# A change to a kernel

A Trainium2 kernel in raw Bass. Each change is traced through the code before it is run; then its result is given, and at the end why.

## The inputs

From the reference program:

~~~python
kernel_name = 'mk_adaln_d1_jaxref_r8_edb1f9'
~~~

The reference program's inputs, by name, type and shape:

~~~text
L0_attn_x: float32 [1, 2048, 256]
L0_attn_A_log: float32 [256, 16]
L0_attn_D_param: float32 [256]
L0_attn_x_proj_w: float32 [160, 256]
L0_attn_dt_proj_w: float32 [256, 128]
L0_attn_dt_proj_b: float32 [256]
L0_ffn_gate_w: float32 [704, 256]
L0_ffn_up_w: float32 [704, 256]
L0_ffn_down_w: float32 [256, 704]
L0_ffn_gate_s: float32 [704]
L0_ffn_up_s: float32 [704]
L0_ffn_down_s: float32 [256]
L0_c: float32 [1, 256]
L0_wmod: float32 [256, 1536]
~~~

## The kernel

This version passes the check below. Parts that the changes do not touch are left out, as marked.

~~~python
import concourse.bass as bass
import concourse.mybir as mybir
from contextlib import ExitStack
F32 = mybir.dt.float32
F32R = mybir.dt.float32r
I32 = mybir.dt.int32
ALU = mybir.AluOpType
ACT = mybir.ActivationFunctionType
P = 128
T = 2048
D = 256
HALVES = D // P
N = 16
R = 128
INTER = 704
FULL = INTER // P
REST = INTER - FULL * P
EPS = 1e-5
CHUNK = [512, 512, 512, 512]
NCH = len(CHUNK)
TOK0 = [sum(CHUNK[:c]) for c in range(NCH)]
NBLK = [s // P for s in CHUNK]
BLK0 = [t // P for t in TOK0]
NPAIR = [b // 2 for b in NBLK]
PAIR0 = [b // 2 for b in BLK0]
UNITS = NCH * N
COL_ALOG = 0
COL_D = COL_ALOG + HALVES * N
COL_DTB = COL_D + HALVES
COL_GS = COL_DTB + HALVES
COL_US = COL_GS + FULL + 1
COL_C = COL_US + FULL
NPACK = COL_C + HALVES
POOL_C = [1, 3, 5, 7, 9, 11, 13]
DVE_C = [n for n in range(N) if n not in POOL_C]
CGROUPS = [POOL_C[i:i + 2] for i in range(0, len(POOL_C), 2)]
PLAN = {
# ... lines 38 to 61 left out
        (-4, "C 0"), (0, "C 1"), (4, "C 2"), (8, "C 3"),
    ],
}
SECOND_LATER = 2
FIRST = {
    "vector": [
        (0, "F st0"), (0, "F st1"), (0, "F agg"), (0, "F nmr"), (1, "S xpT"), (4, "S mod"), (4, "S W"), (7, "F clo"),
        (8, "F delta0"), (8, "F delta1"), (18, "S mod2"), (19, "S gb"), (20, "S equal"), (22, "S wb"), (31, "S same"),
    ],
    "gpsimd": [
        (6, "F u"), (23, "S down"),
    ],
    "scalar": [
        (0, "F rstd"), (0, "F xn0"), (0, "F xn1"), (3, "F hmod0"), (3, "F hmod1"),
        (5, "F abs0"), (5, "F abs1"), (5, "F exp0"), (5, "F exp1"), (6, "F bc"), (6, "F zb0"), (6, "F zb1"), (7, "F ln0"), (7, "F ln1"), (7, "F chi"),
        (18, "S hi0"), (20, "S hi1"), (22, "S same0"), (23, "S same1"), (26, "S down0"), (27, "S down1"),
        (28, "S down2"), (29, "S down3"), (30, "S down4"), (31, "S down5"),
    ],
    "tensor": [
        (0, "S warm"), (0, "S warm"), (0, "S xpT"), (0, "S warm"), (0, "S W"), (1, "S mod"), (2, "F xT"),
        (2, "S warm"), (3, "F z"), (4, "F bc"), (5, "F sp"), (18, "S mod2"), (18, "S gb"), (21, "S wb"), (30, "S same"),
    ],
    "sync": [
        (1, "S wmod"), (1, "S x"), (6, "F bc"), (11, "S ffn"), (12, "S down"),
    ],
}
FINAL = {
    "vector": [
        (0.5, "K x2"), (1, "K st0"), (1, "K st1"), (1, "K agg"), (1, "K nmr"), (2, "K lo0"), (2, "K lo1"), (4, "K hdn0"),
        (6, "K hdn5"), (6, "K hdn1"), (7, "K hdn2"), (8, "K hdn3"), (9, "K hdn4"), (9, "K out0"),
# ... lines 92 to 107 left out
SIDE = 3
RING_DECAY = 2
BANKS = SIDE + 1 + RING_DECAY
PLACE = {
    "F xT": (2, 0), "F z": (2, 0), "F bc": 1, "F sp": (2, 2), "K h2T": (2, 0),
    "K gate0": 0, "K gate1": 1, "K gate2": 0, "K gate3": 1, "K gate4": 0, "K mixed": 2,
    "K up0": 1, "K up1": 0, "K up2": 2, "K up3": 0, "K up4": 1, "K down": (1, 1),
    "S xpT": 2, "S W": 2, "S mod2": 1, "S gb": 1, "S wb": 1, "S same": 1,
}
PLACE_FINAL = {
    "K h2T": (0, 2), "K gate0": 3, "K up0": 4, "K mixed": 5, "K gate1": 0, "K up1": 2,
    "K gate2": 3, "K up2": 4, "K gate3": 1, "K up3": 0, "K gate4": 2, "K up4": 3, "K down": (5, 4),
}
PLACE_FIRST = {"F xT": (0, 1), "S mod": 3, "F z": (4, 5), "F bc": 2, "F sp": (0, 1)}
LEAD = 3
ADD_LAG = 3
KEEP_LAG = 1
WARM_UP = 24
KEEP_WARM = 5
RING_DRV = 12
RING_STATE = 4
GROUP = 2
RING_B = 3
RING_C = 3
FIRST_F = -1
LAST = NCH + 1
def side_tasks(engine, step, slot):
    for plan in (PLAN, FIRST, FINAL):
        for start, task in plan[engine]:
            kind, name = task.split(" ")
            for later in (0, SECOND_LATER) if kind == "F" and plan is PLAN else (0,):
                at = start + later
                if at % N != slot:
                    continue
                if plan is FIRST:
                    chunk = step - FIRST_F - at // N
                    if chunk != 0:
                        continue
                else:
                    chunk = int(step - at // N + {"F": 1, "K": -1, "B": 0, "C": 0}[kind])
                    if not 0 <= chunk < NCH or (kind, chunk) == ("F", 0) or \
                            kind == "F" and (chunk == 1) != (later > 0) or \
                            kind == "K" and (chunk == NCH - 1) != (plan is FINAL):
                        continue
                if name in ("down2", "down3", "out1", "xn1", "st1") and NBLK[chunk] < 4:
                    continue
                yield kind, name, int(chunk)
def add_slot(n):
    return min(n + ADD_LAG, N)
def adds_at(step, slot):
    for n in range(N):
        if add_slot(n) % N == slot and 0 <= step - add_slot(n) // N < NCH:
            yield step - add_slot(n) // N, n
def lagged(step, slot, lag):
    j = step * N + slot - lag
    return [divmod(j, N)] if 0 <= j < UNITS else []
def bank_uses():
    order, count = {}, [0] * BANKS
    for step in range(FIRST_F, LAST + 1):
        for slot in range(N):
            for kind, name, c in side_tasks("tensor", step, slot):
                key = f"{kind} {name}"
                place = PLACE_FINAL if kind == "K" and c == NCH - 1 else PLACE_FIRST if key in PLACE_FIRST and c == 0 \
                    else PLACE
                if key in ("F xT", "F z", "F sp", "K h2T"):
                    uses = [((key, c, h), place[key][h]) for h in range(HALVES)]
                elif name[:4] == "down":
                    blk = int(name[-1])
                    uses = [(("K down", c, blk // 2), place["K down"][blk // 2])] if blk % 2 == 0 else []
# ... lines 177 to 184 left out
def adaln_block(nc, x, wmod, pack, down_s, xprojT, dtprojT, gateT, upT, downT, out):
    USE = bank_uses()
    MAXC = max(CHUNK)
    ctx = ExitStack()
    with ctx:
        def sb(name, shape, dtype=F32):
            return ctx.enter_context(nc.sbuf_tensor(name, shape, dtype))
        def psum(name, words=512):
            return ctx.enter_context(nc.psum_tensor(name, [P, words], F32))
        def sem(name):
            return ctx.enter_context(nc.semaphore(name))
        pack_sb = sb("pack_sb", [P, NPACK])
        xproj_sb = sb("xproj_sb", [P, HALVES, R + 2 * N])
        xbc_sb = sb("xbc_sb", [P, HALVES, 2 * N])
# ... lines 199 to 203 left out
        same = sb("same", [P, HALVES])
        ones = sb("ones", [P, 1])
        needs_full = sb("needs_full", [1, 1], I32)
        down_sb = sb("down_sb", [P, FULL + 1, D])
        gbds = sb("gbds", [P, D])
        ident = sb("ident", [P, P])
        sel = sb("sel", [2 * 2 * N, N], F32R)
        A = sb("A", [P, HALVES * N])
        sigc = sb("sigc", [P, HALVES])
        silc = sb("silc", [P, HALVES])
        silc_wide = sb("silc_wide", [P, HALVES, P])
        mod = sb("mod", [P, 12])
        sgn = sb("sgn", [P, HALVES])
# ... lines 217 to 222 left out
        wb = sb("wb", [P, 2 * FULL + 1])
# ... lines 224 to 231 left out
        rstd = {k: sb(f"rstd_{k}", [P, 4]) for k in "FK"}
        nmr = {k: sb(f"nmr_{k}", [P, 4]) for k in "FK"}
        xn = {k: sb(f"xn_{k}", [P, 4, D]) for k in "FK"}
        hmod = sb("hmod", [P, 2, HALVES, MAXC])
        bc_sb = sb("bc_sb", [2 * N, MAXC])
        c_parts = sb("c_parts", [2 * 2 * N, 2, MAXC], F32R)
        splus = sb("splus", [P, HALVES, MAXC])
        delta = sb("delta", [P, 2, HALVES, MAXC])
        u = sb("u", [P, 2, HALVES, MAXC])
        brow = [sb(f"brow{i}", [P, GROUP, MAXC]) for i in range(RING_B)]
        crow = [sb(f"crow{i}", [P, GROUP, MAXC]) for i in range(RING_C)]
        drv = [sb(f"drv{i}", [P, HALVES, MAXC]) for i in range(RING_DRV)]
# ... lines 244 to 248 left out
        bc_dram = nc.dram_tensor("bc_dram", (2 * N, T), F32, kind="Internal").ap()
# ... lines 250 to 257 left out
        proj_loaded = sem("proj_loaded")
# ... lines 259 to 266 left out
        mod_steps = sem("mod_steps")
# ... lines 268 to 272 left out
        xbc_ready = sem("xbc_ready")
        side_full = [sem(f"side_full{i}") for i in range(BANKS)]
        side_free = [sem(f"side_free{i}") for i in range(BANKS)]
        decay_ready = sem("decay_ready")
        drive_ready = sem("drive_ready")
# ... lines 278 to 281 left out
        sel_ready = sem("sel_ready")
# ... lines 283 to 300 left out
        nmr_ready = {k: sem(f"nmr_ready_{k}") for k in "FK"}
        xn_ready = {k: sem(f"xn_ready_{k}") for k in "FK"}
        spabs_ready = sem("spabs_ready")
        spexp_ready = sem("spexp_ready")
        spln_ready = sem("spln_ready")
        u_ready = sem("u_ready")
        gate5_ready = sem("gate5_ready")
        silu_ready = sem("silu_ready")
        hdn5_ready = sem("hdn5_ready")
        out_stored = sem("out_stored")
        def upto_scan(c, n, h):
            return (c * N + n) * HALVES + h + 1
        def upto_drive(c, n):
            return c * N + n + 1
        def upto_added(c, n):
            return c * N + n + 1
        def upto_kept(c, n):
            j = c * N + n
            return last_kept[j % RING_STATE], 16 * (j // RING_STATE + 1)
        def upto_prod(c, n, h=HALVES - 1):
            if n in POOL_C:
                return prod_pool, c * len(POOL_C) + POOL_C.index(n) + 1
            return prod_dve, (c * len(DVE_C) + DVE_C.index(n)) * HALVES + h + 1
        def c_group(n):
            return next((g, at.index(n)) for g, at in enumerate(CGROUPS) if n in at)
        def side_bank(use):
            i, k = USE[use]
            return side[i], i, k
        def emptied(use):
            i, k = USE[use]
            return side_free[i], k + 1
        def filled(use):
            i, k = USE[use]
            return side_full[i], k + 1
# ... lines 335 to 343 left out
        def _(sp):
            def load_x(c):
                b0, b1 = BLK0[c], BLK0[c] + NBLK[c]
                sp.dma_start(resid[:, b0:b1, :], x_dram[:, b0:b1, :]).then_inc(x_loaded[c], 16)
            def load_brow(c, g):
                group = (c * N) // GROUP + g
                sp.wait_ge(bc_stored, 16 * (c + 1))
                if group >= RING_B:
                    sp.wait_ge(drive_ready, GROUP * (group - RING_B + 1))
                rows = bc_dram[g * GROUP:(g + 1) * GROUP, TOK0[c]:TOK0[c] + CHUNK[c]]
                sp.dma_start(brow[group % RING_B][:, :, 0:CHUNK[c]], rows.partition_broadcast(P))\
                  .then_inc(brow_loaded[group % RING_B], 16)
            def load_crow(c, g):
                at, group = CGROUPS[g], c * len(CGROUPS) + g
                sp.wait_ge(bc_stored, 16 * (c + 1))
                if group >= RING_C:
                    cb, gb = divmod(group - RING_C, len(CGROUPS))
                    sp.wait_ge(*upto_prod(cb, CGROUPS[gb][-1]))
                rows = bc_dram[N + at[0]:N + at[-1] + 1:2, TOK0[c]:TOK0[c] + CHUNK[c]]
                sp.dma_start(crow[group % RING_C][:, 0:len(at), 0:CHUNK[c]], rows.partition_broadcast(P))\
                  .then_inc(crow_loaded[group % RING_C], 16)
            def load_more(name):
                if name == "wmod":
# ... lines 367 to 386 left out
            def keep_last(c, n):
                sp.wait_ge(scan_done, upto_scan(c, n, HALVES - 1))
                sp.dma_start(last[:, n, :], state[(c * N + n) % RING_STATE][:, :, CHUNK[c] - 1],
                             allow_slow_non_contiguous=True).then_inc(upto_kept(c, n)[0], 16)
# ... lines 391 to 412 left out
        def _(pool):
# ... lines 414 to 419 left out
            def side_work(kind, name, c):
                nb, S = NBLK[c], CHUNK[c]
                if kind == "S":
                    pool.wait_ge(down_loaded, 48)
                    pool.wait_ge(gbds_ready, 1)
                    nc.gpsimd.tensor_tensor(down_sb[:, 0:FULL, :], down_sb[:, 0:FULL, :],
                                            gbds[:, :].unsqueeze(1).to_broadcast([P, FULL, D]),
                                            ALU.mult).then_inc(down_scaled, 1)
                    pool.wait_ge(down_scaled, 1)
                    nc.gpsimd.tensor_tensor(down_sb[REST:P, FULL, :], down_sb[REST:P, FULL, :],
                                            gbds[REST:P, :], ALU.mult).then_inc(down_scaled, 1)
                    pool.wait_ge(down_scaled, 2)
                elif name == "u":
                    for h in range(HALVES):
                        pool.wait_ge(*emptied(("F sp", c, h)))
                        pool.wait_ge(*emptied(("F xT", c, h)))
                    nc.gpsimd.tensor_tensor(u[:, c % 2, :, 0:S], delta[:, c % 2, :, 0:S], hmod[:, c % 2, :, 0:S],
                                            ALU.mult).then_inc(u_ready, 1)
            def drive(c, n):
                S, j = CHUNK[c], c * N + n
                if n == 0:
                    pool.wait_ge(u_ready, c + 1)
                if n % GROUP == 0:
                    group = j // GROUP
                    pool.wait_ge(brow_loaded[group % RING_B], 16 * (group // RING_B + 1))
                if j >= RING_DRV:
                    pool.wait_ge(added, j - RING_DRV + 1)
                b = brow[(j // GROUP) % RING_B][:, n % GROUP, 0:S]
                nc.gpsimd.tensor_tensor(drv[j % RING_DRV][:, :, 0:S], u[:, c % 2, :, 0:S],
                                        b.unsqueeze(1).to_broadcast([P, HALVES, S]),
                                        ALU.mult).then_inc(drive_ready, 1)
            def times_c(c, n):
                S, j = CHUNK[c], c * N + n
                g, m = c_group(n)
                group = c * len(CGROUPS) + g
                if m == 0:
                    pool.wait_ge(crow_loaded[group % RING_C], 16 * (group // RING_C + 1))
                row = crow[group % RING_C][:, m, 0:S]
                pool.wait_ge(scan_done, upto_scan(c, n, HALVES - 1))
                nc.gpsimd.tensor_tensor(drv[j % RING_DRV][:, :, 0:S], state[j % RING_STATE][:, :, 0:S],
                                        row.unsqueeze(1).to_broadcast([P, HALVES, S]),
                                        ALU.mult).then_inc(prod_pool, 1)
            for step in steps:
                for slot in range(N):
                    if step == 0 and slot == 0:
                        for n in range(LEAD):
                            drive(0, n)
                    for task in side_tasks("gpsimd", step, slot):
                        side_work(*task)
                    if step >= 0:
                        for c, n in lagged(step, slot, -LEAD):
                            drive(c, n)
# ... lines 472 to 475 left out
        def _(act):
# ... lines 477 to 484 left out
            def side_work(kind, name, c):
# ... lines 486 to 490 left out
                elif name[:4] == "same":
                    k = int(name[4:])
                    act.wait_ge(equal_ready, 1)
                    nc.scalar.activation(gates_flat[:, k, :], gates_flat[:, k, :], ACT.Copy,
                                         accum_out=same[:, k:k + 1]).then_inc(same_ready, 1)
                elif name == "rstd":
                    if kind == "F" and c == 0:
# ... lines 498 to 505 left out
                    q = int(name[2:])
                    act.wait_ge(nmr_ready[kind], c + 1)
                    for b in range(2 * q, 2 * q + 2):
                        ins = nc.scalar.activation(xn[kind][:, b, :], resid[:, BLK0[c] + b, :], ACT.Identity,
                                                   scale=rstd[kind][:, b:b + 1], bias=nmr[kind][:, b:b + 1])
                    ins.then_inc(xn_ready[kind], 1)
                elif name in ("hmod0", "hmod1"):
                    h = int(name[4:])
                    act.wait_ge(mod_steps, 2)
                    if c > 1:
                        act.wait_ge(u_ready, c - 1)
                        act.wait_ge(dterm_done, c - 1)
                    src, i, k = side_bank(("F xT", c, h))
                    act.wait_ge(side_full[i], k + 1)
                    nc.scalar.activation(hmod[:, c % 2, h, 0:S], src[:, 0:S], ACT.Identity,
                                         scale=gmod[:, HALVES + h:HALVES + h + 1], bias=gmod[:, h:h + 1])\
                      .then_inc(side_free[i], 1)
                elif name[:4] == "down":
                    j = int(name[4:])
# ... lines 525 to 527 left out
                    nc.scalar.activation(down_sb[rows, j, :], down_sb[rows, j, :], ACT.Copy,
                                         scale=pack_sb[rows, col:col + 1]).then_inc(down_scaled, 1)
                elif kind == "K" and name[:2] == "hi":
                    h, at = int(name[-1]), 6
                    act.wait_ge(*emptied(("S mod2", 0, 0)))
                    src, i, k = side_bank(("K h2T", c, h))
                    act.wait_ge(side_full[i], k + 1)
                    nc.scalar.activation(h2_hi[:, h, 0:S], src[:, 0:S], ACT.Copy, scale=mod[:, at + 2 + h:at + 3 + h])\
                      .then_inc(h2_hi_ready, 1)
                elif name == "bc":
                    src, i, k = side_bank(("F bc", c, 0))
                    if c:
                        act.wait_ge(bc_stored, 16 * c)
                    act.wait_ge(side_full[i], k + 1)
                    nc.scalar.activation(bc_sb[:, 0:S], src[0:2 * N, 0:S], ACT.Copy).then_inc(bc_ready, 1)
                elif name == "chi":
                    src, i, k = side_bank(("F bc", c, 0))
                    if c > 1:
                        act.wait_ge(row_ready, (c - 1) * len(DVE_C))
                    nc.scalar.activation(c_parts[0:2 * N, c % 2, 0:S], src[0:2 * N, 0:S], ACT.Copy).then_inc(chi_ready, 1)
                elif name in ("abs0", "abs1"):
                    h = int(name[3:])
                    src, i, k = side_bank(("F z", c, h))
                    act.wait_ge(side_full[i], k + 1)
                    nc.scalar.activation(splus[:, h, 0:S], src[:, 0:S], ACT.Abs,
                                         bias=pack_sb[:, COL_DTB + h:COL_DTB + h + 1]).then_inc(spabs_ready, 1)
                elif name in ("zb0", "zb1"):
                    h = int(name[2:])
                    if c > 1:
                        act.wait_ge(u_ready, c - 1)
                    src, i, k = side_bank(("F z", c, h))
                    nc.scalar.activation(delta[:, c % 2, h, 0:S], src[:, 0:S], ACT.Relu, scale=gabs[:, h:h + 1],
                                         bias=zbias[:, h:h + 1]).then_inc(side_free[i], 1)
                elif name in ("exp0", "exp1"):
                    h = int(name[3:])
                    act.wait_ge(spabs_ready, HALVES * c + h + 1)
                    nc.scalar.activation(splus[:, h, 0:S], splus[:, h, 0:S], ACT.Exp, scale=-1.0)\
                      .then_inc(spexp_ready, 1)
                elif name in ("ln0", "ln1"):
# ... lines 567 to 569 left out
                    if k:
                        act.wait_ge(side_free[i], k)
                    nc.scalar.activation(to[:, 0:S], splus[:, h, 0:S], ACT.Ln, bias=1.0).then_inc(side_full[i], 1)
                elif name[:4] == "gate":
                    j = int(name[4:])
# ... lines 575 to 601 left out
            def make_decay(c, n, h):
                S, i = CHUNK[c], upto_scan(c, n, h) - 1
                if i >= RING_DECAY:
                    act.wait_ge(scan_done, i - RING_DECAY + 1)
                nc.scalar.activation(decay[i % RING_DECAY][:, 0:S], delta[:, c % 2, h, 0:S], ACT.Exp,
                                     scale=A[:, h * N + n:h * N + n + 1]).then_inc(decay_ready, 1)
# ... lines 608 to 624 left out
        def _(dve):
            dve.wait_ge(expc_ready, 1)
            nc.vector.tensor_scalar(sigc[:, :], sigc[:, :], 1.0, None, ALU.add).then_inc(silc_steps, 1)
            dve.wait_ge(silc_steps, 1)
            nc.vector.reciprocal(sigc[:, :], sigc[:, :]).then_inc(silc_steps, 1)
# ... lines 630 to 634 left out
              .then_inc(silc_steps, 1)
            dve.wait_ge(A_exp_ready, 1)
            nc.vector.tensor_scalar(A[:, :], A[:, :], -1.0, None, ALU.mult).then_inc(A_ready, 1)
            dve.wait_ge(ident_ready, 2)
            for part in range(2):
                rows, col = slice(part * 2 * N, (part + 1) * 2 * N), part * 2 * N + N
                ins = nc.vector.tensor_copy(sel[rows, :], ident[rows, col:col + N])
            ins.then_inc(sel_ready, 1)
            def side_work(kind, name, c):
                S, nb = CHUNK[c], NBLK[c]
                if name in ("st0", "st1"):
                    if kind == "F":
                        dve.wait_ge(x_loaded[c], 16)
# ... lines 648 to 653 left out
                elif name == "agg":
                    dve.wait_ge(stats_ready[kind], PAIR0[c] + NPAIR[c])
                    for b in range(nb):
                        ins = nc.vector.bn_aggr(meanvar[kind][:, b, :], stats[kind][:, b, :])
# ... lines 658 to 668 left out
                elif name == "clo":
                    src, i, k = side_bank(("F bc", c, 0))
                    dve.wait_ge(chi_ready, c + 1)
                    nc.vector.tensor_tensor(c_parts[2 * N:4 * N, c % 2, 0:S], src[0:2 * N, 0:S],
                                            c_parts[0:2 * N, c % 2, 0:S].bitcast(F32), ALU.subtract)\
                      .then_inc(side_free[i], 1)
                elif name in ("delta0", "delta1"):
                    h = int(name[5:])
                    src, i, k = side_bank(("F sp", c, h))
                    dve.wait_ge(side_full[i], k + 1)
                    nc.vector.scalar_tensor_tensor(delta[:, c % 2, h, 0:S], src[:, 0:S], gabs[:, h:h + 1],
                                                   delta[:, c % 2, h, 0:S], ALU.mult, ALU.add)\
                      .then_inc(side_free[i], 1)
                elif name in ("lo0", "lo1"):
                    h = int(name[2:])
                    dve.wait_ge(h2_hi_ready, HALVES * c + h + 1)
                    src, i, k = side_bank(("K h2T", c, h))
                    nc.vector.scalar_tensor_tensor(h2_lo[:, h, 0:S], src[:, 0:S], mod[:, 8 + h:9 + h],
                                                   h2_hi[:, h, 0:S].bitcast(F32), ALU.mult, ALU.subtract)\
                      .then_inc(side_free[i], 1)
                elif name == "hdn5":
                    src, i, k = side_bank(("K mixed", c, 0))
# ... lines 691 to 694 left out
                    nc.vector.scalar_tensor_tensor(g, src[REST:P, 0:S], wb[REST:P, 2 * FULL:2 * FULL + 1], g,
                                                   ALU.add, ALU.mult).then_inc(side_free[i], 1)
                elif name[:3] == "hdn":
                    j = int(name[3:])
# ... lines 699 to 706 left out
                elif name[:3] == "out":
                    q = int(name[3:])
                    src, i, k = side_bank(("K down", c, q))
                    dve.wait_ge(side_full[i], k + 1)
                    b = BLK0[c] + 2 * q
                    nc.vector.tensor_tensor(resid[:, b:b + 2, :], resid[:, b:b + 2, :],
                                            src[:, :].rearrange("p (b d) -> p b d", b=2), ALU.add)\
                      .then_inc(side_free[i], 1)
            def times_c(c, n, h):
                S, j = CHUNK[c], c * N + n
                if h == 0:
                    dve.wait_ge(row_ready, c * len(DVE_C) + DVE_C.index(n) + 1)
                dve.wait_ge(scan_done, upto_scan(c, n, h))
                nc.vector.tensor_tensor(drv[j % RING_DRV][:, h, 0:S], state[j % RING_STATE][:, h, 0:S],
                                        rows_ps[:, 0:S], ALU.mult).then_inc(prod_dve, 1)
            def scan(c, n, h):
                S, i, j = CHUNK[c], upto_scan(c, n, h) - 1, c * N + n
                dve.wait_ge(decay_ready, i + 1)
                if h == 0:
                    dve.wait_ge(drive_ready, upto_drive(c, n))
                    if c:
                        dve.wait_ge(*upto_kept(c - 1, n))
                    if j >= RING_STATE:
                        cb, nb_ = divmod(j - RING_STATE, N)
                        if nb_ in POOL_C:
                            dve.wait_ge(*upto_prod(cb, nb_))
                        if cb < NCH - 1:
                            dve.wait_ge(*upto_kept(cb, nb_))
                before = last[:, n, h:h + 1] if c else 0.0
                nc.vector.tensor_tensor_scan(state[j % RING_STATE][:, h, 0:S], decay[i % RING_DECAY][:, 0:S],
                                             drv[j % RING_DRV][:, h, 0:S], before,
                                             ALU.mult, ALU.add).then_inc(scan_done, 1)
            clamp_count = [0]
            def clamp_gate(sign, to, gate, use=None):
                def link(ins):
                    clamp_count[0] += 1
                    ins.then_inc(clamp_steps, 1)
                    dve.wait_ge(clamp_steps, clamp_count[0])
# ... lines 745 to 753 left out
            def setup(name):
# ... lines 755 to 765 left out
                elif name == "wb":
# ... lines 767 to 771 left out
                    nc.vector.tensor_copy(wb[REST:P, 2 * FULL:], src[REST:P, 2 * FULL:2 * FULL + 1])
                    nc.vector.tensor_copy(wb[:, FULL:2 * FULL], src[:, FULL:2 * FULL]).then_inc(side_free[i], 1)
                    dve.wait_ge(side_free[i], k + 1)
                elif name == "mod":
                    src, i, k = side_bank(("S mod", 0, 0))
                    dve.wait_ge(side_full[i], k + 1)
                    nc.vector.tensor_copy(mod[:, 0:6], src[:, 0:6]).then_inc(side_free[i], 1)
                    dve.wait_ge(side_free[i], k + 1)
                    nc.vector.tensor_scalar(mod[:, 2:4], mod[:, 2:4], 1.0, None, ALU.add).then_inc(mod_steps, 1)
                    clamp_gate(sgn, ga, mod[:, 4:6])
                    dve.wait_ge(mod_steps, 1)
                    nc.vector.tensor_tensor(gmod[:, 0:HALVES], sgn[:, :], mod[:, 0:2], ALU.mult)
                    nc.vector.tensor_tensor(gabs[:, :], sgn[:, :], ga[:, :], ALU.mult)
                    nc.vector.tensor_tensor(gmod[:, HALVES:], sgn[:, :], mod[:, 2:4], ALU.mult)\
                      .then_inc(mod_steps, 1)
                    dve.wait_ge(mod_steps, 2)
                    nc.vector.reciprocal(rga[:, :], gabs[:, :])
                    nc.vector.tensor_tensor(Dg[:, :], gabs[:, :], pack_sb[:, COL_D:COL_D + HALVES], ALU.mult)\
                      .then_inc(Dg_ready, 1)
                    nc.vector.tensor_tensor(zbias[:, :], gabs[:, :], pack_sb[:, COL_DTB:COL_DTB + HALVES], ALU.mult)\
                      .then_inc(mod_steps, 1)
                    dve.wait_ge(proj_loaded, 32)
                    for k in range(HALVES):
                        ins = nc.vector.tensor_scalar(xbc_sb[:, k, :], xproj_sb[:, k, R:R + 2 * N], sgn[:, k:k + 1], None,
                                                      ALU.mult)
                    ins.then_inc(xbc_ready, 1)
                    dve.wait_ge(Dg_ready, 1)
                    for h in range(HALVES):
                        ins = nc.vector.tensor_scalar(diag_D[:, h, :], ident[:, :], Dg[:, h:h + 1], None, ALU.mult)
                    ins.then_inc(diag_ready, 1)
                    dve.wait_ge(A_ready, 1)
                    for h in range(HALVES):
                        nc.vector.tensor_scalar(A[:, h * N:(h + 1) * N], A[:, h * N:(h + 1) * N], rga[:, h:h + 1], None,
                                                ALU.mult).then_inc(A_ready, 1)
                elif name == "mod2":
                    src, i, k = side_bank(("S mod2", 0, 0))
                    dve.wait_ge(side_full[i], k + 1)
                    nc.vector.tensor_copy(mod[:, 6:8], src[:, 0:2])
                    nc.vector.tensor_scalar(mod[:, 8:10], src[:, 2:4], 1.0, None, ALU.add)\
                      .then_inc(side_free[i], 1)
                elif name == "gb":
                    src, i, k = side_bank(("S gb", 0, 0))
                    dve.wait_ge(side_full[i], k + 1)
                    clamp_gate(row_sgn, row_abs, src[:, 0:D], ("S gb", 0, 0))
                    dve.wait_ge(down_loaded, 48)
# ... lines 817 to 842 left out
        def _(pe):
            def take(use):
                to, i, k = side_bank(use)
                if k:
                    pe.wait_ge(side_free[i], k)
                if i >= SIDE and use[0][0] == "K":
                    pe.wait_ge(scan_done, UNITS * HALVES)
                    pe.wait_ge(prod_dve, NCH * len(DVE_C) * HALVES)
                return to, side_full[i]
# ... lines 852 to 854 left out
            def setup(name):
# ... lines 856 to 860 left out
                if name in ("mod", "mod2"):
                    pe.wait_ge(silc_steps, 3)
                    pe.wait_ge(wmod_loaded if name == "mod" else wmod2_loaded, 16)
                    first, cols = (0, 6) if name == "mod" else (6, 4)
                    for col in range(cols):
# ... lines 866 to 869 left out
                elif name == "gb":
                    pe.wait_ge(silc_steps, 4)
                    pe.wait_ge(wmod2_loaded, 16)
                    for k in range(HALVES):
                        ins = nc.tensor.matmul(to[:, 0:D], silc_wide[:, k, :], wmod_sb[:, k, 5 * D:6 * D],
                                               start=k == 0, stop=k == HALVES - 1)
                elif name == "xpT":
                    pe.wait_ge(proj_loaded, 32)
                    for k in range(HALVES):
                        ins = nc.tensor.transpose(to[:, k * P:(k + 1) * P], xproj_sb[:, k, 0:R], ident[:, :])
                elif name == "W":
                    pe.wait_ge(*emptied(("S xpT", 0, 0)))
                    pe.wait_ge(proj_loaded, 32)
                    for k in range(HALVES):
                        ins = nc.tensor.matmul(to[:, k * D:(k + 1) * D], xprojN[:, k * P:(k + 1) * P], dtproj_sb[:, :],
                                               start=True, stop=True)
                elif name == "wb":
                    pe.wait_ge(ffn_loaded, 64)
                    pe.wait_ge(*emptied(("S mod2", 0, 0)))
                    for j in range(2 * FULL + 1):
                        for k in range(HALVES):
# ... lines 891 to 899 left out
            def product(use, S, M, weights, data):
                to, full = take(use)
                for k in range(HALVES):
                    ins = nc.tensor.matmul(to[0:M, 0:S], weights(k), data(k), start=k == 0, stop=k == HALVES - 1)
                ins.then_inc(full, 1)
            def side_work(kind, name, c, full_weights):
# ... lines 906 to 908 left out
                elif name in ("xT", "h2T"):
                    if c == 0:
                        pe.wait_ge(ident_ready, 2)
                    pe.wait_ge(xn_ready[kind], PAIR0[c] + NPAIR[c])
                    for h in range(HALVES):
                        to, full = take((f"{kind} {name}", c, h))
                        for b in range(nb):
                            ins = nc.tensor.transpose(to[:, b * P:(b + 1) * P],
                                                      xn[kind][:, b, h * P:(h + 1) * P], ident[:, :])
                        ins.then_inc(full, 1)
                elif name == "bc":
                    pe.wait_ge(xbc_ready, 1)
                    product(("F bc", c, 0), S, 2 * N, lambda k: xbc_sb[:, k, :], lambda k: hmod[:, c % 2, k, 0:S])
                elif name == "z":
                    pe.wait_ge(*emptied(("S W", 0, 0)))
                    for h in range(HALVES):
                        pe.wait_ge(*emptied(("F xT", c, h)))
                    for h in range(HALVES):
                        product(("F z", c, h), S, P, lambda k: W_sb[:, k, h * P:(h + 1) * P],
# ... lines 928 to 979 left out
            def hdn5_of(c):
                return emptied(("K mixed", c, 0))
            def spread_row(c, n):
                S, before = CHUNK[c], (c * len(DVE_C) + DVE_C.index(n)) * HALVES
                if n == DVE_C[0]:
                    pe.wait_ge(*emptied(("F bc", c, 0)))
                if c == 0 and n == DVE_C[0]:
                    pe.wait_ge(sel_ready, 1)
                if before:
                    pe.wait_ge(prod_dve, before)
                nc.tensor.matmul(rows_ps[:, 0:S], sel[:, n:n + 1].to_broadcast([2 * 2 * N, P]), c_parts[:, c % 2, 0:S],
                                 start=True, stop=True).then_inc(row_ready, 1)
            def add_dterm(c):
                pe.wait_ge(diag_ready, 1)
                for h in range(HALVES):
                    pe.wait_ge(*emptied(("F xT", c, h)))
                if c:
                    pe.wait_ge(x2_ready, c)
                for b in range(NBLK[c]):
                    for h in range(HALVES):
                        ins = nc.tensor.matmul(sums[:, b * D + h * P:b * D + (h + 1) * P],
                                               hmod[:, c % 2, h, b * P:(b + 1) * P], diag_D[:, h, :],
                                               start=b % 2 == 0 and h == 0, stop=False)
                ins.then_inc(dterm_done, 1)
            def add_state(c, n):
                j = c * N + n
                if n == 0:
                    add_dterm(c)
                pe.wait_ge(*upto_prod(c, n))
                of = drv[j % RING_DRV]
                for b in range(NBLK[c]):
                    for h in range(HALVES):
                        ins = nc.tensor.matmul(sums[:, b * D + h * P:b * D + (h + 1) * P],
                                               of[:, h, b * P:(b + 1) * P], ident[:, :], is_transpose=True,
                                               start=False, stop=n == N - 1 and b % 2 == 1 and h == HALVES - 1)
                ins.then_inc(added, 1)
            def run_step(step, full_weights):
                for n in range(N):
                    spread = 0 <= step < NCH and n in DVE_C
                    follows = (n - 1) % N in DVE_C
                    if spread and not follows:
                        spread_row(step, n)
                    for task in side_tasks("tensor", step, n):
                        side_work(*task, full_weights)
                    if spread and follows:
                        spread_row(step, n)
                    for c, m in adds_at(step, n):
                        add_state(c, m)
# ... lines 1028 to 1037 left out
def kernel(L0_attn_x, L0_attn_A_log, L0_attn_D_param, L0_attn_x_proj_w, L0_attn_dt_proj_w, L0_attn_dt_proj_b,
# ... lines 1039 to 1042 left out
    def cols(v):
        return np.asarray(v).reshape(-1, P).T
# ... lines 1045 to 1065 left out
    args = [nc.dram_tensor(f"in_{k}", v.shape, mybir.dt.from_np(v.dtype), kind="ExternalInput").ap()
            for k, v in arrays.items()]
    out = nc.dram_tensor("out_0", (T, D), F32, kind="ExternalOutput").ap()
# ... lines 1069 to 1072 left out
~~~

## The check

Each version is built for the chip and then run in the instruction-level simulator with its race detector on. The run must end, and the outputs must be finite and agree with the reference within bounds. A version can fail by a data race, a semaphore race, a deadlock, NaN or inf, wrong values, a read of memory that it has not written, or a refusal by the build. The simulator fills memory that was never written with NaN and refuses most reads of bytes that still belong to an earlier tile.

## Change 1, to the kernel above

~~~diff
--- before.py
+++ after.py
@@ -65,24 +65,45 @@
 SECOND_LATER = 2
 FIRST = {
     "vector": [
-        (0, "F st0"), (0, "F st1"), (0, "F agg"), (0, "F nmr"), (1, "S xpT"), (4, "S mod"), (4, "S W"), (7, "F clo"),
-        (8, "F delta0"), (8, "F delta1"), (18, "S mod2"), (19, "S gb"), (20, "S equal"), (22, "S wb"), (31, "S same"),
+        (0, "F st0"), (0, "F st1"), (0, "F agg"), (0, "F nmr"), (1, "S xpT"), (4, "S mod"), (4, "S W"), (5, "S diag"),
+        (6, "F clo"), (8, "F delta0"), (8, "F u0"), (8, "F drive0"), (9, "F delta1"), (9, "F u1"), (9, "F drive1"),
+        (18, "S mod2"), (19, "S gb"), (22, "S wb"), (24, "S equal"), (31, "S same"),
     ],
     "gpsimd": [
-        (6, "F u"), (23, "S down"),
+        (25, "S down"),
     ],
     "scalar": [
-        (0, "F rstd"), (0, "F xn0"), (0, "F xn1"), (3, "F hmod0"), (3, "F hmod1"),
-        (5, "F abs0"), (5, "F abs1"), (5, "F exp0"), (5, "F exp1"), (6, "F bc"), (6, "F zb0"), (6, "F zb1"), (7, "F ln0"), (7, "F ln1"), (7, "F chi"),
-        (18, "S hi0"), (20, "S hi1"), (22, "S same0"), (23, "S same1"), (26, "S down0"), (27, "S down1"),
+        (0, "F rstd"), (0, "F xn0"), (0, "F xn1"), (3, "F hmod0"), (3, "F hmod1"), (4, "F bc"), (4, "F chi"),
+        (5, "F abs0"), (5, "F exp0"), (6, "F ln0"), (6, "F zb0"), (6, "F abs1"), (6, "F exp1"), (7, "F ln1"), (7, "F zb1"),
+        (21, "S hi0"), (23, "S hi1"), (25.5, "S same0"), (26.5, "S same1"), (27, "S down0"), (27.5, "S down1"),
         (28, "S down2"), (29, "S down3"), (30, "S down4"), (31, "S down5"),
     ],
     "tensor": [
-        (0, "S warm"), (0, "S warm"), (0, "S xpT"), (0, "S warm"), (0, "S W"), (1, "S mod"), (2, "F xT"),
-        (2, "S warm"), (3, "F z"), (4, "F bc"), (5, "F sp"), (18, "S mod2"), (18, "S gb"), (21, "S wb"), (30, "S same"),
+        (0, "S warm"), (0, "S warm"), (0, "S xpT"), (0, "S mod"), (1, "S W"), (2, "F xT"),
+        (2, "F bc"), (3, "F z"), (5, "F sp"), (5, "S brow"), (18, "S mod2"), (18, "S gb"), (21, "S wb"), (30, "S same"),
     ],
     "sync": [
-        (1, "S wmod"), (1, "S x"), (6, "F bc"), (11, "S ffn"), (12, "S down"),
+        (1, "S wmod"), (1, "S x"), (1, "S ffn"), (6, "F bc"), (12, "S down"),
+    ],
+}
+CLOSING = {
+    "vector": [
+        (1.5, "K x2"), (1.5, "K st0"), (2, "K st1"), (2, "K agg"), (3.5, "K nmr"), (6.5, "K lo0"), (7, "K lo1"),
+        (13, "K hdn5"), (13.5, "K hdn0"), (14, "K hdn1"), (15, "K hdn2"), (15, "K hdn3"), (15.5, "K hdn4"),
+        (18, "K out0"), (18, "K out1"),
+    ],
+    "gpsimd": [],
+    "scalar": [
+        (3, "K rstd"), (4.5, "K xn0"), (5, "K xn1"), (6, "K hi0"), (6.5, "K hi1"), (8.5, "K gate0"), (8.5, "K gate1"),
+        (9.5, "K gate2"), (10.5, "K gate3"), (10.5, "K gate4"), (11.5, "K mixed"), (12, "K silu"),
+    ],
+    "tensor": [
+        (5, "K h2T"), (7, "K gate0"), (7, "K gate1"), (8, "K gate2"), (9, "K gate3"), (9, "K gate4"), (10, "K mixed"),
+        (11, "K up0"), (12, "K up1"), (14, "K up2"), (14, "K up3"), (15, "K up4"),
+        (17, "K down0"), (17, "K down1"), (17, "K down2"), (17, "K down3"),
+    ],
+    "sync": [
+        (18, "K out0"), (19, "K out1"),
     ],
 }
 FINAL = {
@@ -112,10 +133,14 @@
     "F xT": (2, 0), "F z": (2, 0), "F bc": 1, "F sp": (2, 2), "K h2T": (2, 0),
     "K gate0": 0, "K gate1": 1, "K gate2": 0, "K gate3": 1, "K gate4": 0, "K mixed": 2,
     "K up0": 1, "K up1": 0, "K up2": 2, "K up3": 0, "K up4": 1, "K down": (1, 1),
-    "S xpT": 2, "S W": 2, "S mod2": 1, "S gb": 1, "S wb": 1, "S same": 1,
+    "S xpT": 2, "S W": 2, "S brow": 2, "S mod2": 1, "S gb": 1, "S wb": 1, "S same": 1,
+}
+PLACE_CLOSING = {
+    "K h2T": (0, 1), "K gate0": 2, "K gate1": 0, "K gate2": 1, "K gate3": 2, "K gate4": 0, "K mixed": 1,
+    "K up0": 2, "K up1": 0, "K up2": 1, "K up3": 2, "K up4": 0, "K down": (1, 2),
 }
 PLACE_FINAL = {
-    "K h2T": (0, 2), "K gate0": 3, "K up0": 4, "K mixed": 5, "K gate1": 0, "K up1": 2,
+    "K h2T": (0, 1), "K gate0": 3, "K up0": 4, "K mixed": 5, "K gate1": 0, "K up1": 2,
     "K gate2": 3, "K up2": 4, "K gate3": 1, "K up3": 0, "K gate4": 2, "K up4": 3, "K down": (5, 4),
 }
 PLACE_FIRST = {"F xT": (0, 1), "S mod": 3, "F z": (4, 5), "F bc": 2, "F sp": (0, 1)}
@@ -131,8 +156,10 @@
 RING_C = 3
 FIRST_F = -1
 LAST = NCH + 1
+def finish(chunk):
+    return FINAL if chunk == NCH - 1 else CLOSING if chunk == NCH - 2 else PLAN
 def side_tasks(engine, step, slot):
-    for plan in (PLAN, FIRST, FINAL):
+    for plan in (PLAN, FIRST, CLOSING, FINAL):
         for start, task in plan[engine]:
             kind, name = task.split(" ")
             for later in (0, SECOND_LATER) if kind == "F" and plan is PLAN else (0,):
@@ -147,7 +174,7 @@
                     chunk = int(step - at // N + {"F": 1, "K": -1, "B": 0, "C": 0}[kind])
                     if not 0 <= chunk < NCH or (kind, chunk) == ("F", 0) or \
                             kind == "F" and (chunk == 1) != (later > 0) or \
-                            kind == "K" and (chunk == NCH - 1) != (plan is FINAL):
+                            kind == "K" and plan is not finish(chunk):
                         continue
                 if name in ("down2", "down3", "out1", "xn1", "st1") and NBLK[chunk] < 4:
                     continue
@@ -167,7 +194,8 @@
         for slot in range(N):
             for kind, name, c in side_tasks("tensor", step, slot):
                 key = f"{kind} {name}"
-                place = PLACE_FINAL if kind == "K" and c == NCH - 1 else PLACE_FIRST if key in PLACE_FIRST and c == 0 \
+                place = PLACE_FINAL if kind == "K" and c == NCH - 1 else \
+                    PLACE_CLOSING if kind == "K" and c == NCH - 2 else PLACE_FIRST if key in PLACE_FIRST and c == 0 \
                     else PLACE
                 if key in ("F xT", "F z", "F sp", "K h2T"):
                     uses = [((key, c, h), place[key][h]) for h in range(HALVES)]
@@ -207,7 +235,7 @@
         down_sb = sb("down_sb", [P, FULL + 1, D])
         gbds = sb("gbds", [P, D])
         ident = sb("ident", [P, P])
-        sel = sb("sel", [2 * 2 * N, N], F32R)
+        sel = sb("sel", [2 * 2 * N, N + 1], F32R)
         A = sb("A", [P, HALVES * N])
         sigc = sb("sigc", [P, HALVES])
         silc = sb("silc", [P, HALVES])
@@ -304,6 +332,8 @@
         spexp_ready = sem("spexp_ready")
         spln_ready = sem("spln_ready")
         u_ready = sem("u_ready")
+        first_u_ready = sem("first_u_ready")
+        first_drive_ready = sem("first_drive_ready")
         gate5_ready = sem("gate5_ready")
         silu_ready = sem("silu_ready")
         hdn5_ready = sem("hdn5_ready")
@@ -311,7 +341,7 @@
         def upto_scan(c, n, h):
             return (c * N + n) * HALVES + h + 1
         def upto_drive(c, n):
-            return c * N + n + 1
+            return c * N + n
         def upto_added(c, n):
             return c * N + n + 1
         def upto_kept(c, n):
@@ -321,6 +351,8 @@
             if n in POOL_C:
                 return prod_pool, c * len(POOL_C) + POOL_C.index(n) + 1
             return prod_dve, (c * len(DVE_C) + DVE_C.index(n)) * HALVES + h + 1
+        def u_made(c):
+            return (u_ready, c) if c else (first_u_ready, HALVES)
         def c_group(n):
             return next((g, at.index(n)) for g, at in enumerate(CGROUPS) if n in at)
         def side_bank(use):
@@ -349,7 +381,7 @@
                 group = (c * N) // GROUP + g
                 sp.wait_ge(bc_stored, 16 * (c + 1))
                 if group >= RING_B:
-                    sp.wait_ge(drive_ready, GROUP * (group - RING_B + 1))
+                    sp.wait_ge(drive_ready, GROUP * (group - RING_B + 1) - 1)
                 rows = bc_dram[g * GROUP:(g + 1) * GROUP, TOK0[c]:TOK0[c] + CHUNK[c]]
                 sp.dma_start(brow[group % RING_B][:, :, 0:CHUNK[c]], rows.partition_broadcast(P))\
                   .then_inc(brow_loaded[group % RING_B], 16)
@@ -437,9 +469,9 @@
                                             ALU.mult).then_inc(u_ready, 1)
             def drive(c, n):
                 S, j = CHUNK[c], c * N + n
-                if n == 0:
-                    pool.wait_ge(u_ready, c + 1)
-                if n % GROUP == 0:
+                if n == (c == 0):
+                    pool.wait_ge(*u_made(c))
+                if n % GROUP == 0 or j == 1:
                     group = j // GROUP
                     pool.wait_ge(brow_loaded[group % RING_B], 16 * (group // RING_B + 1))
                 if j >= RING_DRV:
@@ -462,7 +494,7 @@
             for step in steps:
                 for slot in range(N):
                     if step == 0 and slot == 0:
-                        for n in range(LEAD):
+                        for n in range(1, LEAD):
                             drive(0, n)
                     for task in side_tasks("gpsimd", step, slot):
                         side_work(*task)
@@ -509,11 +541,13 @@
                         ins = nc.scalar.activation(xn[kind][:, b, :], resid[:, BLK0[c] + b, :], ACT.Identity,
                                                    scale=rstd[kind][:, b:b + 1], bias=nmr[kind][:, b:b + 1])
                     ins.then_inc(xn_ready[kind], 1)
+                    if kind == "K" and c == NCH - 1 and q == NPAIR[c] - 1:
+                        nc.scalar.preload_act_table_set("silu_and_others")
                 elif name in ("hmod0", "hmod1"):
                     h = int(name[4:])
                     act.wait_ge(mod_steps, 2)
                     if c > 1:
-                        act.wait_ge(u_ready, c - 1)
+                        act.wait_ge(*u_made(c - 2))
                         act.wait_ge(dterm_done, c - 1)
                     src, i, k = side_bank(("F xT", c, h))
                     act.wait_ge(side_full[i], k + 1)
@@ -554,7 +588,8 @@
                 elif name in ("zb0", "zb1"):
                     h = int(name[2:])
                     if c > 1:
-                        act.wait_ge(u_ready, c - 1)
+                        act.wait_ge(*u_made(c - 2))
+                    act.wait_ge(mod_steps, 3)
                     src, i, k = side_bank(("F z", c, h))
                     nc.scalar.activation(delta[:, c % 2, h, 0:S], src[:, 0:S], ACT.Relu, scale=gabs[:, h:h + 1],
                                          bias=zbias[:, h:h + 1]).then_inc(side_free[i], 1)
@@ -638,7 +673,8 @@
             dve.wait_ge(ident_ready, 2)
             for part in range(2):
                 rows, col = slice(part * 2 * N, (part + 1) * 2 * N), part * 2 * N + N
-                ins = nc.vector.tensor_copy(sel[rows, :], ident[rows, col:col + N])
+                nc.vector.tensor_copy(sel[rows, 0:N], ident[rows, col:col + N])
+                ins = nc.vector.tensor_copy(sel[rows, N:N + 1], ident[rows, part * 2 * N:part * 2 * N + 1])
             ins.then_inc(sel_ready, 1)
             def side_work(kind, name, c):
                 S, nb = CHUNK[c], NBLK[c]
@@ -679,6 +715,20 @@
                     nc.vector.scalar_tensor_tensor(delta[:, c % 2, h, 0:S], src[:, 0:S], gabs[:, h:h + 1],
                                                    delta[:, c % 2, h, 0:S], ALU.mult, ALU.add)\
                       .then_inc(side_free[i], 1)
+                elif name in ("u0", "u1"):
+                    h = int(name[1:])
+                    dve.wait_ge(*emptied(("F sp", c, h)))
+                    dve.wait_ge(*emptied(("F xT", c, h)))
+                    nc.vector.tensor_tensor(u[:, c % 2, h, 0:S], delta[:, c % 2, h, 0:S],
+                                            hmod[:, c % 2, h, 0:S], ALU.mult).then_inc(first_u_ready, 1)
+                elif name in ("drive0", "drive1"):
+                    h = int(name[5:])
+                    src, i, k = side_bank(("S brow", 0, 0))
+                    if h == 0:
+                        dve.wait_ge(side_full[i], k + 1)
+                    dve.wait_ge(first_u_ready, h + 1)
+                    nc.vector.tensor_tensor(drv[0][:, h, 0:S], u[:, c % 2, h, 0:S], src[:, 0:S], ALU.mult)\
+                      .then_inc(first_drive_ready, 1)
                 elif name in ("lo0", "lo1"):
                     h = int(name[2:])
                     dve.wait_ge(h2_hi_ready, HALVES * c + h + 1)
@@ -722,8 +772,11 @@
             def scan(c, n, h):
                 S, i, j = CHUNK[c], upto_scan(c, n, h) - 1, c * N + n
                 dve.wait_ge(decay_ready, i + 1)
+                if j == 0:
+                    dve.wait_ge(first_drive_ready, h + 1)
+                elif h == 0:
+                    dve.wait_ge(drive_ready, upto_drive(c, n))
                 if h == 0:
-                    dve.wait_ge(drive_ready, upto_drive(c, n))
                     if c:
                         dve.wait_ge(*upto_kept(c - 1, n))
                     if j >= RING_STATE:
@@ -784,17 +837,18 @@
                     nc.vector.tensor_tensor(gabs[:, :], sgn[:, :], ga[:, :], ALU.mult)
                     nc.vector.tensor_tensor(gmod[:, HALVES:], sgn[:, :], mod[:, 2:4], ALU.mult)\
                       .then_inc(mod_steps, 1)
+                    dve.wait_ge(proj_loaded, 32)
+                    for k in range(HALVES):
+                        ins = nc.vector.tensor_scalar(xbc_sb[:, k, :], xproj_sb[:, k, R:R + 2 * N], sgn[:, k:k + 1], None,
+                                                      ALU.mult)
+                    ins.then_inc(xbc_ready, 1)
+                elif name == "diag":
                     dve.wait_ge(mod_steps, 2)
                     nc.vector.reciprocal(rga[:, :], gabs[:, :])
                     nc.vector.tensor_tensor(Dg[:, :], gabs[:, :], pack_sb[:, COL_D:COL_D + HALVES], ALU.mult)\
                       .then_inc(Dg_ready, 1)
                     nc.vector.tensor_tensor(zbias[:, :], gabs[:, :], pack_sb[:, COL_DTB:COL_DTB + HALVES], ALU.mult)\
                       .then_inc(mod_steps, 1)
-                    dve.wait_ge(proj_loaded, 32)
-                    for k in range(HALVES):
-                        ins = nc.vector.tensor_scalar(xbc_sb[:, k, :], xproj_sb[:, k, R:R + 2 * N], sgn[:, k:k + 1], None,
-                                                      ALU.mult)
-                    ins.then_inc(xbc_ready, 1)
                     dve.wait_ge(Dg_ready, 1)
                     for h in range(HALVES):
                         ins = nc.vector.tensor_scalar(diag_D[:, h, :], ident[:, :], Dg[:, h:h + 1], None, ALU.mult)
@@ -873,6 +927,11 @@
                     for k in range(HALVES):
                         ins = nc.tensor.matmul(to[:, 0:D], silc_wide[:, k, :], wmod_sb[:, k, 5 * D:6 * D],
                                                start=k == 0, stop=k == HALVES - 1)
+                elif name == "brow":
+                    pe.wait_ge(*emptied(("F bc", 0, 0)))
+                    pe.wait_ge(sel_ready, 1)
+                    ins = nc.tensor.matmul(to[:, 0:CHUNK[0]], sel[:, N:N + 1].to_broadcast([2 * 2 * N, P]),
+                                           c_parts[:, 0, 0:CHUNK[0]], start=True, stop=True)
                 elif name == "xpT":
                     pe.wait_ge(proj_loaded, 32)
                     for k in range(HALVES):
@@ -918,6 +977,8 @@
                         ins.then_inc(full, 1)
                 elif name == "bc":
                     pe.wait_ge(xbc_ready, 1)
+                    for h in range(HALVES):
+                        pe.wait_ge(*emptied(("F xT", c, h)))
                     product(("F bc", c, 0), S, 2 * N, lambda k: xbc_sb[:, k, :], lambda k: hmod[:, c % 2, k, 0:S])
                 elif name == "z":
                     pe.wait_ge(*emptied(("S W", 0, 0)))
~~~

### Trace

1. The hunks in diff order.
 - FIRST: vector gains "S diag", "F u0/u1", "F drive0/drive1"; gpsimd loses "F u"; scalar, tensor and sync tasks are reordered; tensor gains "S brow".
 - CLOSING: a new plan for K of chunk NCH-2 = 2.
 - PLACE: "S brow" goes to side bank 2. PLACE_CLOSING is new, and PLACE_FINAL h2T becomes (0, 1).
 - `finish`, `side_tasks`, `bank_uses`: choose the plan and place per chunk.
 - `sel` grows to [64, 17]. Semaphores first_u_ready and first_drive_ready are new.
 - `upto_drive` and `load_brow` drop one; `u_made` is new; pool `drive` and the opening loop start at n = 1.
 - Scalar: a table preload, `u_made` waits, and a mod_steps >= 3 wait in zb.
 - Vector: `sel` column N, u0/u1, drive0/drive1, scan waits, and "mod" split into "mod" and "diag".
 - Tensor: a "brow" matmul, and F bc waits for emptied F xT.

2. Does the new `sel` column pick the right row? Part 0 copies `ident[0:32, 0:1]`, so row 0 is one. Part 1 copies `ident[32:64, 32:33]`, so row 32 is one. `c_parts` rows 0:32 are the high parts and 32:64 the low parts, so the matmul broadcasts row 0 of bc, which is B for n = 0. The output is 512 fp32, one bank. `sel_ready` is waited for by the new matmul. The arithmetic is sound.

3. Are the drive counts consistent? Pool now skips j = 0, so after j = 1 drive_ready is 1. `upto_drive(0, 1)` is 1, `upto_drive(1, 0)` is 16, which is j = 1..16. `load_brow` at group 3 waits for 2*1-1 = 1, meaning j = 1, the only Pool reader of group 0. At j = 1, `j == 1` gives the brow_loaded[0] >= 16 wait. drv[0] is reused at j = 12 after added >= 1. These hold.

4. Is u ordered? For c = 0, `n == (c == 0)` is true at n = 1, and Pool waits first_u_ready >= 2. u0 waits emptied F sp (bank 0, second use, side_free[0] >= 2) and emptied F xT. For c = 1, `u_made(1)` is (u_ready, 1), the first Pool u. hmod for c = 2 waits `u_made(0)`, both vector halves. `drive1` waits first_u_ready >= 2, and scan j = 0 waits first_drive_ready h + 1. Closed by these waits.

5. Did moving zbias to "diag" leave a reader early? mod_steps goes 1, 2 in "mod" and 3 in "diag". zb now has `act.wait_ge(mod_steps, 3)`. xbc_ready is raised in "mod" at vector slot 4, ahead of PE's bc, which waits for it. Decay's A wait is in lines left out; the A update still increments A_ready as before.

6. Does the new startup order block? PE runs xpT, mod, W, xT, bc, z, brow. W needs emptied xpT, a vector task at slot 1. xT needs xn from scalar. bc needs xbc_ready from vector "mod" and emptied F xT from scalar hmod, which needs mod_steps 2. None of those needs anything later on PE: "S mod" needs only PE's mod. brow needs emptied F bc, from vector clo at slot 6, which needs scalar chi at slot 4. That order closes up to brow.

7. Now side bank 2 by count. "F bc" is in PLACE_FIRST at 2, and "S xpT", "S W", "S brow" are in PLACE at 2. In tensor order at step -1: xpT k = 0, W k = 1, F bc k = 2, brow k = 3. F xT (0, 1), F z (4, 5), F sp (0, 1) and mod (3) lie elsewhere. The tail of `bank_uses` is left out, but `emptied` and `filled` both use k + 1, so k counts uses per bank.

8. Who releases each use? `side_free[i]` is raised for xpT and W by the vector tasks (left out, but `emptied(("S xpT", 0, 0))` and `emptied(("S W", 0, 0))` are waited for). F bc is released by clo's `.then_inc(side_free[i], 1)`; the scalar bc and chi raise other semaphores. That makes 3.

9. Who releases brow? Its only readers are drive0 and drive1. They take `src, i, k = side_bank(("S brow", 0, 0))`, `drive0` waits `side_full[i], k + 1` = 4, and both end with `.then_inc(first_drive_ready, 1)`. Neither increments side_free[2]. "S brow" is in no other engine's plan, and unchanged hidden lines cannot name it. So after the startup side_free[2] stays at 3.

10. What comes next on bank 2? PLACE puts "F xT" of chunk 1 at (2, 0), half 0 in bank 2. `take` reads `if k: pe.wait_ge(side_free[i], k)`, with k = 4 if this is the next use. The exact slot is in the PLAN lines left out. Whichever use comes first (F xT, F z, or ln's write for F sp with `act.wait_ge(side_free[i], k)`) has k = 4 and needs a fourth increment.

11. Could some other task supply that increment? Increments on side_free[2] come only from readers of bank 2 uses. Every later use first waits for its own k, so its reader cannot run. FIRST's later setup (mod2, gb, wb, same) sits in bank 1. So the fourth increment never arrives: PE, or scalar, stands still.

12. Does the halt stay local? Chunk 1's hmod needs PE's xT, so its delta and u never appear. Chunk 0's K tasks also use bank 2, for instance "K mixed": 2. PE is in order and stops at the take, so later `add_state` calls stop too, `added` stalls, and the scan starves. Every engine ends waiting.

13. The remaining hunks. CLOSING uses half slots such as 1.5 on vector and scalar; the loops of those engines are left out, though FINAL already has 0.5 on vector. CLOSING's tensor and sync slots are integers, matching `for n in range(N)`. Banks 0 to 2 stay below SIDE, so the `i >= SIDE` wait does not apply to it. Whether `preload_act_table_set` is accepted cannot be settled from the printed lines.

14. Could a race be met before the hang? Before the block, brow's c_parts reads follow clo through side_free[2] >= 3, clo follows chi, drive0 follows side_full, and drv[0] is read after first_drive_ready. No unordered pair was found among them. The forecast is a hang at the first bank 2 use after "S brow", certain on every schedule because the release is missing rather than late. A build refusal of the preload call is a lesser possibility.

Verdict before the run: it deadlocks (chance of passing: 5 in 100).

### Result

The version failed with a data race.

~~~text
RaceCondition: Single-core race (core 0)
READ(delta) without proper synchronization with prior op WRITE(delta) which is Activation instruction #18, but this READ is only synchronized with Activation instructions through #17.
Prior Instruction I-615 : ACT Activation wait:S[mod_steps]>=3 out=[dt.float32@delta_set:[[2048, 128], [1, 512]]] in=[dt.float32@decay0_set:[[512, 128], [1, 512]], dt.float32@zbias_set:[[2, 128], [1, 1]], dt.float32@gabs_set:[[2, 128], [1, 1]], 0] func=ActivationFunctionType.Relu  update:S[side_free4]++1
Current Instruction I-1281 : DVE TensorScalarPtr wait:S[side_full0]>=2 out=[dt.float32@delta_set:[[2048, 128], [1, 512]]] in=[dt.float32@side0_set:[[512, 128], [1, 512]], dt.float32@gabs_set:[[2, 128], [1, 1]], dt.float32@delta_set:[[2048, 128], [1, 512]]] op0=AluOpType.mult reverse0=False op1=AluOpType.add reverse1=False apply_transpose=False is_tensor_scalar_addr=False is_scalar_tensor_tensor=True is_tensor_tensor_scan=False negate_second_output=False  update:S[side_free0]++1
~~~

## Trying a fix

The message sets I-1281, the DVE `delta0`, against I-615, the ACT Relu of `zb0` (Activation instruction #18). Both touch `delta[:, 0, 0, :]`. `delta0` waits for `side_full0 >= 2`, which `ln0` raises, and that covers Activation only through #17. The old list ran both zb tasks before both ln tasks, so that wait implied the Relu. The new FIRST scalar line puts `ln0` before `zb0`, and `ln1` before `zb1`: the second half has the same slip. The repair makes delta wait for the Relu's own increment, `emptied(("F z", c, h))`, here `side_free4 >= 1`; this keeps the new order. The missing release found in step 9 is mended too: `drive1` raises `side_free[2]`, and the second half's scan waits for that count.

~~~diff
--- before.py
+++ after.py
@@ -711,4 +711,5 @@
                 elif name in ("delta0", "delta1"):
                     h = int(name[5:])
+                    dve.wait_ge(*emptied(("F z", c, h)))
                     src, i, k = side_bank(("F sp", c, h))
                     dve.wait_ge(side_full[i], k + 1)
@@ -729,5 +730,5 @@
                     dve.wait_ge(first_u_ready, h + 1)
                     nc.vector.tensor_tensor(drv[0][:, h, 0:S], u[:, c % 2, h, 0:S], src[:, 0:S], ALU.mult)\
-                      .then_inc(first_drive_ready, 1)
+                      .then_inc(side_free[i] if h else first_drive_ready, 1)
                 elif name in ("lo0", "lo1"):
                     h = int(name[2:])
@@ -774,5 +775,5 @@
                 dve.wait_ge(decay_ready, i + 1)
                 if j == 0:
-                    dve.wait_ge(first_drive_ready, h + 1)
+                    dve.wait_ge(*(emptied(("S brow", 0, 0)) if h else (first_drive_ready, 1)))
                 elif h == 0:
                     dve.wait_ge(drive_ready, upto_drive(c, n))
~~~

Each delta now follows its Relu, and the zb tasks need nothing from delta, so the wait closes no cycle. Bank 2 gets its fourth increment from `drive1`, which follows `drive0` on the same engine, so the next user passes. Later increments of that bank follow the counted ones through `take`, or for `F sp` through ln's own `act.wait_ge(side_free[i], k)`. The remaining risk is the CLOSING plan, whose hidden waits were written for other orders and which the first run did not reach. Chance of passing: 77 in 100.

The patched version passed the check.

The run confirms the three hunks together; it tests none alone, and the patched version was not run on a chip. The patch cures the race and keeps the ln-first order. The wait holds for every chunk, perhaps needlessly for later ones, as PLAN's scalar order is left out. Putting zb before ln in FIRST would also mend it. "the zb tasks need nothing from delta" fails for c > 1: `act.wait_ge(*u_made(c - 2))` follows an earlier delta, which by itself closes no cycle. For later chunks PLACE puts both halves of `F sp` in bank 2, so `ln1` waits for the release by `delta0`, which now waits for `zb0`. That no cycle arises there rests on PLAN's scalar order, which is left out; the run showed none. CLOSING's "hidden waits" are a guess.

## Why change 1 failed

The rule that decides is the code's own semaphores, with the statement of the Trainium skill's page "PSUM — Partial Sum Buffer" that the scalar queue is strict FIFO: within that queue, a wait on one compute task's increment covers that task and the compute that stands before it, and nothing behind it. That order alone protected delta before the change.

For the second fault: a bank's use that raises no `side_free` leaves the next user's count short.

A chip is exposed too: engines synchronise only through semaphores, so the vector engine can read delta before zb has written it. Whether a chip would lose that race in a given run was not tried.

The trace in hindsight. Step 5 followed zb only to its wait: "zb now has `act.wait_ge(mod_steps, 3)`", and asked about zbias. It never asked who reads zb's output. Step 1 called the scalar tasks merely "reordered", and step 14's search for unordered pairs covered brow and drv, not delta. Listing what `delta0` waits for, `dve.wait_ge(side_full[i], k + 1)` alone, against the printed task order would have shown the race. Step 4 closed u without that input.

Steps 9 to 12 found a real missing release, which the patched version supplies from `drive1`. A hang from it is likely but not run, since the race stopped the first run and the patched version mends both. Step 14's forecast of the result, and so the verdict, was false: the check reported the race on delta. That does not refute the missing release.

To carry over. When tasks on one engine are reordered, check each access on another engine whose wait counts only one of them. That wait covers another of these tasks only where it still stands earlier in the queue, or where another semaphore orders it.
